# A change to a kernel

A Trainium2 kernel in raw Bass. Each change is traced through the code before it is run; then its result is given, and at the end why.

## The inputs

From the reference program:

~~~python
kernel_name = 'mk_gnn_preln_d2_gnn_r32_b4cbd6'
~~~

The reference program's inputs, by name, type and shape:

~~~text
x: float32 [50000, 256]
src: int32 [50000]
dst: int32 [50000]
edge_type_8: int32 [50000]
L0_gnn_weight: float32 [8, 256, 256]
L0_gnn_bias: float32 [256]
L1_gnn_W_self: float32 [256, 256]
L1_gnn_W_neigh: float32 [256, 256]
~~~

## The kernel

This version passes the check below.

~~~python
import concourse.bass as bass
from concourse import mybir
from contextlib import ExitStack
F32 = mybir.dt.float32
F16 = mybir.dt.float16
I32 = mybir.dt.int32
ALU = mybir.AluOpType
ACT = mybir.ActivationFunctionType
P = 128
D = 256
KC = D // P
N = 50000
NE = 50000
R = 8
TOPK = 32
B = 4
BE = B * P
TILES = 392
NB = TILES // B
NBT = 106
SLOTS = NBT * B
COLS = 512
NPAD = TILES * P
SPARE = NPAD
ROWS = NPAD + BE
LOW = 2048
LOWBITS = 11
EPS = 1e-5
NEG = -3.0e38
assert TILES * P >= N and (NE + R * (BE - 1)) // BE <= NBT and NB % 2 == 0 and NBT % 2 == 0
def pipeline(eng, nb, *parts):
    deepest = max(lag for _, lag in parts)
    first, last = 2 + deepest, nb - 3 + deepest % 2
    def step(i, t):
        for part, lag in parts:
            b = t - lag
            if i is not None:
                part(i * 2 + b, i + b // 2, b % 2)
            elif 0 <= b < nb:
                part(b, b // 2, b % 2)
    for t in range(first):
        step(None, t)
    with eng.Fori(0, (last + 1 - first) // 2) as i:
        step(i, first)
        step(i, first + 1)
    for t in range(last + 1, nb + deepest):
        step(None, t)
def wait_from(eng, sem, value, batch, first):
    if not isinstance(batch, int) or batch >= first:
        eng.wait_ge(sem, value)
class Steps:
    def __init__(self, sem, per):
        self.sem, self.per = sem, per
    def start(self, batch):
        self.base, self.k = batch * self.per, 0
    def mark(self, ins):
        ins.then_inc(self.sem, 1)
        self.k += 1
        assert self.k <= self.per
        return self.base + self.k
def graph_layers(nc, x, src, dst, etype, w_rel, bias, w_self, w_neigh, out):
    agg = nc.dram_tensor("agg", [ROWS, D], F32).ap()
    hs = nc.dram_tensor("hs", [NPAD, D], F32).ap()
    key0_rows = nc.dram_tensor("key0_rows", [SLOTS * P], F32).ap()
    key1_rows = nc.dram_tensor("key1_rows", [NPAD], F32).ap()
    low1_rows = nc.dram_tensor("low1_rows", [NPAD], F32).ap()
    ctx = ExitStack()
    with ctx:
        def sb(name, shape, dt=F32):
            return ctx.enter_context(nc.sbuf_tensor(name, shape, dt))
        def sem(name):
            return ctx.enter_context(nc.semaphore(name))
        def pair(name):
            return [sem(f"{name}_even"), sem(f"{name}_odd")]
        bank = [ctx.enter_context(nc.psum_tensor(f"bank{i}", [P, 512], F32)) for i in range(8)]
        iota_i = sb("iota_i", [P, COLS], I32)
        iota_f = sb("iota_f", [P, COLS])
        iota_h = sb("iota_h", [P, COLS], F16)
        part_i = sb("part_i", [P, 1], I32)
        part_f = sb("part_f", [P, 1])
        spare_i = sb("spare_i", [P, B], I32)
        spare_f = sb("spare_f", [P, B])
        ident = sb("ident", [P, P])
        ones = sb("ones", [P, COLS])
        before = sb("before", [P, P])
        upto = sb("upto", [P, BE])
        eps = sb("eps", [P, 1])
        bias2 = sb("bias2", [P, 2, D])
        w0 = sb("w0", [P, R, KC, D])
        w1 = sb("w1", [P, KC, 2 * D])
        NAMES = ("type", "src", "dst")
        raw = {n: sb(f"raw_{n}", [P, COLS // P, P], I32) for n in NAMES}
        rawf = {n: sb(f"rawf_{n}", [P, COLS // P, P]) for n in NAMES}
        tab = {n: sb(f"tab_{n}", [P, COLS]) for n in NAMES}
        lowrow = sb("lowrow", [P, COLS // P, P])
        src_i = sb("src_i", [P, COLS], I32)
        dst_i = sb("dst_i", [P, COLS], I32)
        tmp_i = sb("tmp_i", [P, COLS], I32)
        tmp_f = sb("tmp_f", [P, COLS])
        SLOT_TILE, SLOT_ROW, LOW7, HIGH7, VALUES, FIELDS = 0, 1, 2, 3, 4, 7
        fields = sb("fields", [P, COLS, FIELDS])
        def field(k):
            return fields[:, :, k]
        LOW_HIGH = slice(2, 4)
        node_high = sb("node_high", [P, COLS])
        scan = sb("scan", [P, R, TILES])
        mask = sb("mask", [P, TILES])
        pos = sb("pos", [P, COLS])
        tot = sb("tot", [P, R])
        cnt_i = sb("cnt_i", [P, R], I32)
        nbat = sb("nbat", [P, R])
        incl = sb("incl", [P, R])
        off = sb("off", [P, R])
        btype_f = sb("btype_f", [1, P])
        btype = sb("btype", [1, P], I32)
        key0 = sb("key0", [P, COLS])
        from0 = sb("from0", [P, COLS], I32)
        deg_lo = sb("deg_lo", [P, TILES], F16)
        deg_hi = sb("deg_hi", [P, TILES], F16)
        def two(name, shape, dt=F32):
            return [sb(f"{name}{p}", shape, dt) for p in range(2)]
        rows_in = two("rows_in", [P, B, D])
        h = two("h", [P, B, D])
        hT = two("hT", [P, KC, BE])
        msg = two("msg", [P, B * D])
        pick = [[sb(f"pick{p}{j}", [P, (j + 1) * P]) for j in range(B)] for p in range(2)]
        keyrow = two("keyrow", [P, BE])
        lowkey = two("lowkey", [P, BE])
        lowT = two("lowT", [P, BE], F16)
        gidx = two("gidx", [P, B], I32)
        sidx = two("sidx", [P, B], I32)
        keycol = two("keycol", [P, B])
        highcol = two("highcol", [P, B])
        seen = two("seen", [P, B])
        extra = two("extra", [P, B])
        stats = two("stats", [P, B, 6])
        mv = two("mv", [P, B, 2])
        std = two("std", [P, B])
        rstd = two("rstd", [P, B])
        shift = two("shift", [P, B])
        deg = two("deg", [P, B])
        minus_mean = two("minus_mean", [P, B])
        total_n = two("total_n", [P, B])
        squares = two("squares", [P, B])
        act_junk = sb("act_junk", [P, B, D])
        agg_in = two("agg_in", [P, B, D])
        x2 = two("x2", [P, B, D])
        self_sb = two("self_sb", [P, B, D])
        neigh = two("neigh", [P, B, D])
        top = two("top", [P, B, D])
        lowhigh = two("lowhigh", [P, B, 2])
        fields4 = two("fields4", [P, B, FIELDS])
        one_tile, one_high, one_row, one_low = ([t[:, :, :].bitcast(F16) for t in pair_]
                                                for pair_ in (x2, neigh, h, top))
        work = sb("work", [P, B, D])
        best = sb("best", [P, B, 8])
        junk = scan
        consts = sem("consts")
        raw_in = sem("raw_in")
        weights_in = sem("weights_in")
        own = sem("own")
        dve_ready = sem("dve_ready")
        pe_done = sem("pe_done")
        rawf_done = sem("rawf_done")
        key1_stored = sem("key1_stored")
        fields_done = sem("fields_done")
        row_hot = sem("row_hot")
        values_hot = sem("values_hot")
        hot = sem("hot")
        hot_used = sem("hot_used")
        keyT_done = sem("keyT_done")
        key0_stored = sem("key0_stored")
        btype_done = sem("btype_done")
        gathered0 = pair("gathered0")
        bias_in = sem("bias_in")
        agg_set = sem("agg_set")
        added0 = pair("added0")
        keys0_in = pair("keys0_in")
        staged0 = sem("staged0")
        node_hot = sem("node_hot")
        degrees0 = sem("degrees0")
        stats0 = sem("stats0")
        var0 = sem("var0")
        std0 = sem("std0")
        recip0 = sem("recip0")
        rstd0 = sem("rstd0")
        col0 = sem("col0")
        h0 = sem("h0")
        pick0 = sem("pick0")
        hTmm0 = sem("hTmm0")
        hT0 = sem("hT0")
        msgmm0 = sem("msgmm0")
        msg0 = sem("msg0")
        extra0 = sem("extra0")
        sidx0 = sem("sidx0")
        loaded = pair("loaded")
        relu_n = sem("relu_n")
        x2_done = sem("x2_done")
        sum_n = sem("sum_n")
        mean_n = sem("mean_n")
        var_n = sem("var_n")
        std_n = sem("std_n")
        recip_n = sem("recip_n")
        rstd_n = sem("rstd_n")
        h_n = sem("h_n")
        hTtr = sem("hTtr")
        hT_n = sem("hT_n")
        mm_n = sem("mm_n")
        neigh_n = sem("neigh_n")
        self_n = sem("self_n")
        topk_own = sem("topk_own")
        top_n = sem("top_n")
        y_n = sem("y_n")
        y_stored = pair("y_stored")
        top_stored = pair("top_stored")
        spare_set = sem("spare_set")
        gathered1 = pair("gathered1")
        added1 = pair("added1")
        keys1_in = pair("keys1_in")
        staged1 = sem("staged1")
        col1 = sem("col1")
        pick1 = sem("pick1")
        degmm = sem("degmm")
        deg_own = sem("deg_own")
        rdeg1 = sem("rdeg1")
        foldmm = sem("foldmm")
        msg1 = sem("msg1")
        extra1 = sem("extra1")
        sidx1 = sem("sidx1")
        DEG = 2
        agg_halves = agg.rearrange("(s p r f) d -> s p r (f d)", s=2, p=P, f=2)
        passed = sem("passed")
        def wait_alone(eng, sem, value):
            eng.wait_ge(sem, value)
            eng.sem_inc(passed, 1)
        def edge0_over(eng):
            for q in range(2):
                eng.wait_ge(added0[q], 16 * B * (NBT // 2))
        def node_over(eng):
            for q in range(2):
                eng.wait_ge(y_stored[q], 16 * (NB // 2))
                eng.wait_ge(top_stored[q], 16 * (NB // 2))
        block = ctx.enter_context(nc.Block())
        @block.sync
        def _(sp):
            full = NE // P
            for name, a in zip(NAMES, (etype, src, dst)):
                sp.wait_ge(consts, 1)
                c3 = (COLS // P - 1) * P
                sp.dma_start(raw[name][:, 0:3, :],
                             a[0:c3 * P].rearrange("(c r p) -> r c p", r=P, p=P)).then_inc(raw_in, 16)
                sp.dma_start(raw[name][0:full - c3, 3, :],
                             a[c3 * P:full * P].rearrange("(r p) -> r p", p=P)).then_inc(raw_in, 16)
                sp.dma_start(raw[name][full - c3:full - c3 + 1, 3, 0:NE - full * P],
                             a[full * P:NE].rearrange("(r p) -> r p", r=1)).then_inc(raw_in, 16)
            for k in range(2):
                sp.dma_start(bias2[:, k, :], bias.unsqueeze(0).to_broadcast([P, D])).then_inc(bias_in, 16)
            sp.wait_ge(bias_in, 32)
            bias2_row = bias2[:, :, :].rearrange("p k d -> p (k d)")
            for s in range(2):
                sp.dma_start(agg_halves[s], bias2_row.unsqueeze(1).to_broadcast([P, ROWS // (4 * P), 2 * D])
                             ).then_inc(agg_set, 16)
                sp.dma_start(out[SPARE + s * BE // 2:SPARE + (s + 1) * BE // 2, :].rearrange("(p k) d -> p (k d)", k=2),
                             bias2_row).then_inc(spare_set, 16)
            for r in range(R):
                sp.dma_start(w0[:, r, :, :], w_rel[r].rearrange("(c k) d -> k c d", c=KC)).then_inc(weights_in, 16)
            sp.dma_start(w1[:, :, 0:D], w_neigh.rearrange("(c k) d -> k c d", c=KC)).then_inc(weights_in, 16)
            sp.dma_start(w1[:, :, D:2 * D], w_self.rearrange("(c k) d -> k c d", c=KC)).then_inc(weights_in, 16)
            def store_rows(dram, tile, tiles, done):
                whole = tiles // P
                v = dram[0:whole * P * P].rearrange("(c r p) -> r c p", r=P, p=P)
                sp.dma_start(v, tile[:, 0:whole, :]).then_inc(done, 16)
                sp.dma_start(dram[whole * P * P:tiles * P].rearrange("(r p) -> r p", p=P),
                             tile[0:tiles - whole * P, whole, :]).then_inc(done, 16)
            sp.wait_ge(rawf_done, 1)
            store_rows(key1_rows, rawf["dst"], TILES, key1_stored)
            store_rows(low1_rows, lowrow, TILES, key1_stored)
            sp.wait_ge(keyT_done, 1)
            store_rows(key0_rows, rawf["src"], SLOTS, key0_stored)
            sp.wait_ge(key0_stored, 32)
            def load_keys0(b, r, p):
                wait_from(sp, pick0, b - 1, b, 2)
                sp.dma_start(keyrow[p][:, :], key0_rows[bass.ds(b * BE, BE)].unsqueeze(0).to_broadcast([P, BE])
                             ).then_inc(keys0_in[p], 16)
            pipeline(sp, NBT, (load_keys0, 0))
            edge0_over(sp)
            def load_nodes(b, r, p):
                wait_from(sp, x2_done, b - 1, b, 2)
                last = isinstance(b, int) and b == NB - 1
                parts = (N - (NB - 1) * BE) // B if last else P
                rows = x[(NB - 1) * BE:N, :] if last else x[bass.ds(b * BE, BE), :]
                sp.dma_start(rows_in[p][0:parts, :, :].rearrange("p j d -> p (j d)"),
                             rows.rearrange("(p j) d -> p (j d)", j=B)).then_inc(loaded[p], 16)
                sp.dma_start(agg_in[p][:, :, :].rearrange("p j d -> p (j d)"),
                             agg[bass.ds(b * BE, BE), :].rearrange("(p j) d -> p (j d)", j=B)).then_inc(loaded[p], 16)
            def store_y(b, r, p):
                sp.wait_ge(y_n, b + 1)
                sp.dma_start(out[bass.ds(b * BE, BE), :].rearrange("(p j) d -> p (j d)", j=B),
                             msg[p][:, :]).then_inc(y_stored[p], 16)
            def store_top(b, r, p):
                sp.wait_ge(top_n, b + 1)
                sp.dma_start(hs[bass.ds(b * BE, BE), :].rearrange("(p j) d -> p (j d)", j=B),
                             top[p][:, :, :].rearrange("p j d -> p (j d)")).then_inc(top_stored[p], 16)
            pipeline(sp, NB, (load_nodes, 0), (store_y, 3), (store_top, 4))
            node_over(sp)
            sp.wait_ge(key1_stored, 64)
            def load_keys1(b, r, p):
                wait_from(sp, pick1, b - 1, b, 2)
                for tile, rows in ((keyrow, key1_rows), (lowkey, low1_rows)):
                    sp.dma_start(tile[p][:, :], rows[bass.ds(b * BE, BE)].unsqueeze(0).to_broadcast([P, BE])
                                 ).then_inc(keys1_in[p], 16)
            pipeline(sp, NB, (load_keys1, 0))
            sp.wait_ge(spare_set, 32)
            for q in range(2):
                sp.wait_ge(added1[q], 16 * B * (NB // 2))
        @block.gpsimd
        def _(pool):
            last = COLS // P - 1
            nc.gpsimd.memset(raw["type"][:, last, :], R)
            nc.gpsimd.memset(raw["src"][:, last, :], 0)
            nc.gpsimd.memset(raw["dst"][:, last, :], N).then_inc(consts, 1)
            nc.gpsimd.memset(ident[:, :], 0.0)
            nc.gpsimd.memset(ones[:, :], 1.0)
            nc.gpsimd.memset(before[:, :], 1.0)
            nc.gpsimd.memset(upto[:, :], 1.0)
            nc.gpsimd.memset(eps[:, :], EPS)
            for q in range(2):
                nc.gpsimd.memset(rows_in[q][:, :, :], 0.0)
            nc.gpsimd.memset(pos[:, :], 0.0).then_inc(consts, 1)
            pool.wait_ge(consts, 2)
            nc.gpsimd.affine_select(out=ident[:, :], in_=ident[:, :], compare_op=ALU.not_equal, fill=1.0,
                                    base=0, pattern=[[-1, P]], channel_multiplier=1)
            nc.gpsimd.affine_select(out=before[:, :], in_=before[:, :], compare_op=ALU.is_ge, fill=0.0,
                                    base=-1, pattern=[[1, P]], channel_multiplier=-1)
            nc.gpsimd.affine_select(out=upto[:, BE - P:BE], in_=upto[:, BE - P:BE], compare_op=ALU.is_ge,
                                    fill=0.0, base=0, pattern=[[-1, P]], channel_multiplier=1)
            nc.gpsimd.iota(part_i[:, :], pattern=[[0, 1]], base=0, channel_multiplier=1)
            nc.gpsimd.iota(spare_i[:, :], pattern=[[P, B]], base=SPARE, channel_multiplier=1)
            nc.gpsimd.iota(iota_i[:, :], pattern=[[1, COLS]], base=0, channel_multiplier=0).then_inc(consts, 1)
            def gather0(b, r, p):
                wait_from(pool, h0, b - 1, b, 2)
                wait_alone(pool, staged0, b + 1)
                for j in range(B):
                    pool.indirect_dma_start(
                        out=rows_in[p][:, j, :], out_offset=None, in_=x[:, :],
                        in_offset=bass.IndirectOffsetOnAxis(ap=gidx[p][:, j:j + 1], axis=0),
                    ).then_inc(gathered0[p], 16)
            def add0(b, r, p):
                pool.wait_ge(msg0, b + 1)
                wait_from(pool, added0[1 - p], 16 * B * (r + p), b, 1)
                wait_alone(pool, sidx0, b + 1)
                for j in range(B):
                    pool.indirect_dma_start(
                        out=agg[:, :], out_offset=bass.IndirectOffsetOnAxis(ap=sidx[p][:, j:j + 1], axis=0),
                        in_=msg[p][:, j * D:(j + 1) * D], in_offset=None, compute_op=ALU.add,
                    ).then_inc(added0[p], 16)
            pool.wait_ge(agg_set, 32)
            pipeline(pool, NBT, (gather0, 0), (add0, 3))
            edge0_over(pool)
            def relu_agg(b, r, p):
                wait_alone(pool, loaded[p], 32 * (r + 1))
                nc.gpsimd.tensor_scalar_max(agg_in[p][:, :, :], agg_in[p][:, :, :], 0.0).then_inc(relu_n, 1)
            def residual(b, r, p):
                wait_from(pool, y_n, b - 1, b, 2)
                pool.wait_ge(relu_n, b + 1)
                nc.gpsimd.tensor_tensor(x2[p][:, :, :], rows_in[p][:, :, :], agg_in[p][:, :, :],
                                        ALU.add).then_inc(x2_done, 1)
            def add_self(b, r, p):
                pool.wait_ge(self_n, b + 1)
                wait_from(pool, y_stored[p], 16 * r, b, 2)
                pool.wait_ge(x2_done, b + 1)
                nc.gpsimd.tensor_tensor(msg[p][:, :].rearrange("p (j d) -> p j d", j=B), x2[p][:, :, :],
                                        self_sb[p][:, :, :], ALU.add).then_inc(y_n, 1)
            pipeline(pool, NB, (relu_agg, 0), (add_self, 2), (residual, 0))
            node_over(pool)
            pool.wait_ge(spare_set, 32)
            def gather1(b, r, p):
                wait_from(pool, foldmm, 2 * b - 2, b, 2)
                wait_alone(pool, staged1, b + 1)
                for j in range(B):
                    pool.indirect_dma_start(
                        out=rows_in[p][:, j, :], out_offset=None, in_=hs[:, :],
                        in_offset=bass.IndirectOffsetOnAxis(ap=gidx[p][:, j:j + 1], axis=0),
                    ).then_inc(gathered1[p], 16)
            def add1(b, r, p):
                wait_from(pool, added1[1 - p], 16 * B * (r + p), b, 1)
                pool.wait_ge(msg1, b + 1)
                wait_alone(pool, sidx1, b + 1)
                for j in range(B):
                    pool.indirect_dma_start(
                        out=out[:, :], out_offset=bass.IndirectOffsetOnAxis(ap=sidx[p][:, j:j + 1], axis=0),
                        in_=msg[p][:, j * D:(j + 1) * D], in_offset=None, compute_op=ALU.add,
                    ).then_inc(added1[p], 16)
            pipeline(pool, NB, (gather1, 0), (add1, 3))
        @block.vector
        def _(dve):
            count = [0]
            def link(ins):
                count[0] += 1
                ins.then_inc(own, 1)
                dve.wait_ge(own, count[0])
            v = nc.vector
            dve.wait_ge(consts, 3)
            v.tensor_copy(iota_f[:, :], iota_i[:, :])
            v.tensor_copy(iota_h[:, :], iota_i[:, :])
            v.tensor_copy(part_f[:, :], part_i[:, :])
            link(v.tensor_copy(spare_f[:, :], spare_i[:, :]))
            dve.wait_ge(raw_in, 16 * 9)
            for n in NAMES:
                link(v.tensor_copy(rawf[n][:, :, :], raw[n][:, :, :]))
            link(v.tensor_scalar(raw["type"][:, :, :], raw["dst"][:, :, :], P - 1, None, ALU.bitwise_and))
            link(v.tensor_copy(lowrow[:, :, :], raw["type"][:, :, :]))
            v.memset(key0[:, SLOTS:COLS], float(N)).then_inc(rawf_done, 1)
            for k, n in enumerate(NAMES):
                dve.wait_ge(pe_done, k + 1)
                link(v.tensor_copy(tab[n][:, :], bank[k][:, :]))
            v.tensor_copy(src_i[:, :], tab["src"][:, :])
            link(v.tensor_copy(dst_i[:, :], tab["dst"][:, :]))
            for whole, table in ((src_i, field(VALUES)), (dst_i, field(VALUES + 1))):
                link(v.tensor_scalar(tmp_i[:, :], whole[:, :], LOW - 1, None, ALU.bitwise_and))
                link(v.tensor_copy(table, tmp_i[:, :]))
            high_parts = field(VALUES + 2)
            link(v.tensor_scalar(tmp_i[:, :], src_i[:, :], LOWBITS, None, ALU.arith_shift_right))
            link(v.tensor_scalar(high_parts, tmp_i[:, :], 32.0, 1024.0, ALU.mult, ALU.add))
            link(v.tensor_scalar(tmp_i[:, :], dst_i[:, :], LOWBITS, None, ALU.arith_shift_right))
            link(v.tensor_tensor(high_parts, high_parts, tmp_i[:, :], ALU.add))
            link(v.tensor_scalar(tmp_i[:, :], dst_i[:, :], P - 1, None, ALU.bitwise_and))
            link(v.tensor_copy(field(LOW7), tmp_i[:, :]))
            link(v.tensor_scalar(tmp_i[:, :], dst_i[:, :], 7, None, ALU.arith_shift_right))
            v.tensor_copy(field(HIGH7), tmp_i[:, :])
            link(v.tensor_copy(node_high[:, :], tmp_i[:, :]))
            for r in range(R):
                link(v.tensor_scalar(mask[:, :], tab["type"][:, 0:TILES], float(r), None, ALU.is_equal))
                link(v.tensor_tensor_scan(scan[:, r, :], ones[:, 0:TILES], mask[:, :], 0.0, ALU.mult, ALU.add))
                link(v.tensor_copy(tot[:, r:r + 1], scan[:, r, TILES - 1:TILES]))
            v.memset(btype_f[:, :], 0.0).then_inc(dve_ready, 1)
            dve.wait_ge(pe_done, 4)
            before_me, total = bank[3][:, 0:R], bank[4][:, 0:R]
            link(v.tensor_scalar(cnt_i[:, :], total, float(BE - 1), None, ALU.add))
            link(v.tensor_scalar(cnt_i[:, :], cnt_i[:, :], 9, None, ALU.arith_shift_right))
            link(v.tensor_copy(nbat[:, :], cnt_i[:, :]))
            link(v.tensor_tensor_scan(incl[:, :], ones[:, 0:R], nbat[:, :], 0.0, ALU.mult, ALU.add))
            link(v.tensor_tensor(off[:, :], incl[:, :], nbat[:, :], ALU.subtract))
            link(v.scalar_tensor_tensor(off[:, :], off[:, :], float(BE), before_me, ALU.mult, ALU.add))
            for r in range(R):
                link(v.tensor_scalar(mask[:, :], tab["type"][:, 0:TILES], float(r), None, ALU.is_equal))
                link(v.scalar_tensor_tensor(tmp_f[:, 0:TILES], scan[:, r, :], off[:, r:r + 1], mask[:, :],
                                            ALU.add, ALU.mult))
                link(v.tensor_tensor(pos[:, 0:TILES], pos[:, 0:TILES], tmp_f[:, 0:TILES], ALU.add))
            link(v.tensor_scalar(tmp_i[:, :], pos[:, :], -1.0, None, ALU.add))
            link(v.tensor_scalar(src_i[:, :], tmp_i[:, :], P - 1, None, ALU.bitwise_and))
            link(v.tensor_copy(field(SLOT_ROW), src_i[:, :]))
            link(v.tensor_scalar(tmp_i[:, :], tmp_i[:, :], 7, None, ALU.arith_shift_right))
            link(v.tensor_copy(field(SLOT_TILE), tmp_i[:, :]))
            link(v.tensor_copy(src_i[:, :], tab["src"][:, :]))
            for r in range(R - 1):
                link(v.scalar_tensor_tensor(btype_f[:, :], iota_f[0:1, 0:P], incl[0:1, r:r + 1], btype_f[:, :],
                                            ALU.is_ge, ALU.add))
            v.tensor_copy(btype[:, :], btype_f[:, :]).then_inc(btype_done, 1)
            def one_hots(b, r, p):
                wait_from(dve, hot_used, b - 1, b, 2)
                v.tensor_copy(fields4[p][:, :, :], fields[:, bass.ds(b * B, B), :]).then_inc(fields_done, 1)
                dve.wait_ge(fields_done, b + 1)
                for j in range(B):
                    f = [fields4[p][:, j, k:k + 1] for k in range(FIELDS)]
                    v.tensor_scalar(one_low[p][:, j, 0:P], iota_h[:, 0:P], f[SLOT_ROW], None,
                                    ALU.is_equal).then_inc(row_hot, 1)
                    v.tensor_scalar(one_row[p][:, j, 0:P], iota_h[:, 0:P], f[SLOT_ROW], f[VALUES], ALU.is_equal,
                                    ALU.mult)
                    last = v.tensor_scalar(one_tile[p][:, j, 0:SLOTS], iota_h[:, 0:SLOTS], f[SLOT_TILE], None,
                                           ALU.is_equal)
                last.then_inc(hot, 1)
            pipeline(dve, NB, (one_hots, 0))
            dve.wait_ge(hot_used, NB)
            m = [bank[k][:, 0:SLOTS] for k in range(3)]
            s = slice(0, SLOTS)
            link(v.tensor_copy(tmp_i[:, s], m[2]))
            link(v.tensor_scalar(dst_i[:, s], tmp_i[:, s], 31, None, ALU.bitwise_and))
            link(v.tensor_copy(tmp_f[:, s], dst_i[:, s]))
            v.memset(from0[:, SLOTS:COLS], 0)
            link(v.scalar_tensor_tensor(from0[:, s], tmp_f[:, s], float(LOW), m[1], ALU.mult, ALU.add))
            link(v.tensor_scalar(dst_i[:, s], tmp_i[:, s], 1023, 5, ALU.bitwise_and, ALU.arith_shift_right))
            link(v.tensor_copy(tmp_f[:, s], dst_i[:, s]))
            link(v.scalar_tensor_tensor(key0[:, s], tmp_f[:, s], float(LOW), m[0], ALU.mult, ALU.add))
            link(v.tensor_scalar(tmp_f[:, s], m[2], 0.5, float(N), ALU.is_lt, ALU.mult))
            link(v.tensor_tensor(key0[:, s], key0[:, s], tmp_f[:, s], ALU.add))
            v.tensor_copy(tmp_f[:, 0:1], key0[:, 0:1]).then_inc(dve_ready, 1)
            dve.wait_ge(pe_done, 5)
            v.tensor_copy(rawf["src"][:, :, :], bank[4][:, :].rearrange("p (c q) -> p c q", q=P)
                          ).then_inc(keyT_done, 1)
            def picks(p, done):
                for j in reversed(range(B)):
                    last = v.scalar_tensor_tensor(pick[p][j][:, :], keyrow[p][:, 0:(j + 1) * P],
                                                  keycol[p][:, j:j + 1], upto[:, (B - 1 - j) * P:BE],
                                                  ALU.is_equal, ALU.mult, accum_out=seen[p][:, j:j + 1])
                last.then_inc(done, 1)
            def targets(b, p, picked, extra_sem, done):
                dve.wait_ge(picked, b + 1)
                v.scalar_tensor_tensor(extra[p][:, :], seen[p][:, :], 1.5, spare_f[:, :], ALU.is_gt,
                                       ALU.mult).then_inc(extra_sem, 1)
                dve.wait_ge(extra_sem, b + 1)
                v.tensor_tensor(sidx[p][:, :], extra[p][:, :], keycol[p][:, :], ALU.max).then_inc(done, 1)
            def statistics(b, p, source, stats_sem, var_sem):
                for j in range(B):
                    last = v.bn_stats(stats[p][:, j, :], source[p][:, j, :])
                last.then_inc(stats_sem, 1)
                wait_alone(dve, stats_sem, b + 1)
                for j in range(B):
                    last = v.bn_aggr(mv[p][:, j, :], stats[p][:, j, :])
                last.then_inc(var_sem, 1)
            def scales(b, p, std_sem, recip_sem, done):
                dve.wait_ge(std_sem, b + 1)
                v.reciprocal(rstd[p][:, :], std[p][:, :]).then_inc(recip_sem, 1)
                dve.wait_ge(recip_sem, b + 1)
                v.scalar_tensor_tensor(shift[p][:, :], mv[p][:, :, 0], -1.0, rstd[p][:, :], ALU.mult,
                                       ALU.mult).then_inc(done, 1)
            for b in range(2):
                v.tensor_copy(gidx[b][:, :], from0[:, b * B:(b + 1) * B]).then_inc(staged0, 1)
            def edge0_front(b, r, p):
                wait_from(dve, sidx0, b - 1, b, 2)
                v.tensor_copy(lowhigh[p][:, :, :], fields[:, bass.ds(b * B, B), LOW_HIGH])
                v.tensor_copy(keycol[p][:, :], key0[:, bass.ds(b * B, B)]).then_inc(col0, 1)
                dve.wait_ge(keys0_in[p], 16 * (r + 1))
                dve.wait_ge(col0, b + 1)
                picks(p, pick0)
                wait_from(dve, degrees0, b - 1, b, 2)
                for j in range(B):
                    v.tensor_scalar(one_low[p][:, j, 0:P], iota_h[:, 0:P], lowhigh[p][:, j, 0:1], None, ALU.is_equal)
                    last = v.tensor_scalar(one_high[p][:, j, 0:TILES], iota_h[:, 0:TILES], lowhigh[p][:, j, 1:2],
                                           None, ALU.is_equal)
                last.then_inc(node_hot, 1)
                dve.wait_ge(gathered0[p], 16 * B * (r + 1))
                v.tensor_copy(gidx[p][:, :], from0[:, bass.ds(b * B + 2 * B, B)]).then_inc(staged0, 1)
                statistics(b, p, rows_in, stats0, var0)
                scales(b, p, std0, recip0, rstd0)
            def edge0_back(b, r, p):
                wait_from(dve, added0[p], 16 * B * r, b, 2)
                targets(b, p, pick0, extra0, sidx0)
            pipeline(dve, NBT, (edge0_front, 0), (edge0_back, 1))
            edge0_over(dve)
            dve.wait_ge(degrees0, NBT)
            t_ = slice(0, TILES)
            link(v.tensor_copy(tmp_i[:, t_], bank[DEG][:, t_]))
            link(v.tensor_scalar(dst_i[:, t_], tmp_i[:, t_], LOW - 1, None, ALU.bitwise_and))
            link(v.tensor_copy(deg_lo[:, :], dst_i[:, t_]))
            link(v.tensor_tensor(deg_hi[:, :], tmp_i[:, t_], deg_lo[:, :], ALU.subtract))
            steps = Steps(topk_own, 2 * (TOPK // 8) * 2)
            def node_front(b, r, p):
                dve.wait_ge(std_n, b + 1)
                v.reciprocal(rstd[p][:, :], std[p][:, :]).then_inc(recip_n, 1)
                dve.wait_ge(recip_n, b + 1)
                v.tensor_tensor(shift[p][:, :], minus_mean[p][:, :], rstd[p][:, :], ALU.mult).then_inc(rstd_n, 1)
            def node_top(b, r, p):
                halves = [range(0, B // 2), range(B // 2, B)]
                ready = [None, None]
                steps.start(b)
                for k in range(TOPK // 8):
                    for half in range(2):
                        if k == 0:
                            wait_alone(dve, neigh_n, b + 1)
                        else:
                            wait_alone(dve, topk_own, ready[half])
                        for j in halves[half]:
                            last = v.max(best[:, j, :], (work if k else neigh[p])[:, j, :])
                        ready[half] = steps.mark(last)
                    for half in range(2):
                        wait_alone(dve, topk_own, ready[half])
                        for j in halves[half]:
                            last = v.match_replace(work[:, j, :], best[:, j, :],
                                                   (work if k else neigh[p])[:, j, :], NEG)
                        ready[half] = steps.mark(last)
                wait_from(dve, top_stored[p], 16 * r, b, 2)
                for half in range(2):
                    dve.wait_ge(topk_own, ready[half])
                    for j in halves[half]:
                        last = v.scalar_tensor_tensor(top[p][:, j, :], work[:, j, :], NEG, neigh[p][:, j, :],
                                                      ALU.is_equal, ALU.mult)
                last.then_inc(top_n, 1)
            pipeline(dve, NB, (node_front, 0), (node_top, 2))
            node_over(dve)
            for b in range(2):
                v.tensor_copy(gidx[b][:, :], src_i[:, b * B:(b + 1) * B]).then_inc(staged1, 1)
            degs = Steps(deg_own, 2)
            def edge1_front(b, r, p):
                wait_from(dve, sidx1, b - 1, b, 2)
                v.tensor_copy(highcol[p][:, :], node_high[:, bass.ds(b * B, B)])
                v.tensor_copy(keycol[p][:, :], tab["dst"][:, bass.ds(b * B, B)]).then_inc(col1, 1)
                dve.wait_ge(keys1_in[p], 32 * (r + 1))
                wait_from(dve, foldmm, 2 * b - 2, b, 2)
                v.tensor_scalar(lowT[p][:, :], lowkey[p][:, :], part_f[:, 0:1], None, ALU.is_equal)
                dve.wait_ge(col1, b + 1)
                picks(p, pick1)
            def edge1_back(b, r, p):
                dve.wait_ge(gathered1[p], 16 * B * (r + 1))
                v.tensor_copy(gidx[p][:, :], src_i[:, bass.ds(b * B + 2 * B, B)]).then_inc(staged1, 1)
                dve.wait_ge(degmm, b + 1)
                degs.start(b)
                for j in range(B):
                    last = v.scalar_tensor_tensor(junk[:, j, :], iota_f[:, 0:TILES], highcol[p][:, j:j + 1],
                                                  bank[j][:, 0:TILES], ALU.is_equal, ALU.mult,
                                                  accum_out=deg[p][:, j:j + 1])
                dve.wait_ge(deg_own, degs.mark(last))
                dve.wait_ge(deg_own, degs.mark(v.tensor_scalar_max(deg[p][:, :], deg[p][:, :], 1.0)))
                wait_from(dve, msg1, b - 1, b, 2)
                v.reciprocal(rstd[p][:, :], deg[p][:, :]).then_inc(rdeg1, 1)
                wait_from(dve, added1[p], 16 * B * r, b, 2)
                targets(b, p, pick1, extra1, sidx1)
            pipeline(dve, NB, (edge1_front, 0), (edge1_back, 1))
        @block.scalar
        def _(act):
            def normalise(b, p, source, var_sem, std_sem, rstd_sem, done):
                act.wait_ge(var_sem, b + 1)
                nc.scalar.activation(std[p][:, :], mv[p][:, :, 1], ACT.Sqrt, bias=eps[:, 0:1]).then_inc(std_sem, 1)
                act.wait_ge(rstd_sem, b + 1)
                for j in range(B):
                    last = nc.scalar.activation(h[p][:, j, :], source[p][:, j, :], ACT.Relu,
                                                bias=shift[p][:, j:j + 1], scale=rstd[p][:, j:j + 1])
                last.then_inc(done, 1)
            def value_rows(b, r, p):
                wait_from(act, hot_used, b - 1, b, 2)
                for j in range(B):
                    act.wait_ge(row_hot, b * B + j + 1)
                    for k in range(1, 3):
                        last = nc.scalar.activation(one_row[p][:, j, k * P:(k + 1) * P], one_low[p][:, j, 0:P],
                                                    ACT.Copy, scale=fields4[p][:, j, VALUES + k:VALUES + k + 1])
                last.then_inc(values_hot, 1)
            pipeline(act, NB, (value_rows, 0))
            def edge0_front(b, r, p):
                normalise(b, p, rows_in, var0, std0, rstd0, h0)
            def edge0_turned(b, r, p):
                wait_from(act, msgmm0, 2 * b - 2, b, 2)
                act.wait_ge(hTmm0, b + 1)
                for c in range(KC):
                    last = nc.scalar.copy(hT[p][:, c, :], bank[c][:, :])
                last.then_inc(hT0, 1)
            def edge0_back(b, r, p):
                wait_from(act, added0[p], 16 * B * r, b, 2)
                for half in range(2):
                    act.wait_ge(msgmm0, 2 * b + half + 1)
                    last = nc.scalar.copy(msg[p][:, half * 512:(half + 1) * 512], bank[4 + 2 * p + half][:, :])
                last.then_inc(msg0, 1)
            pipeline(act, NBT, (edge0_turned, 1), (edge0_front, 0), (edge0_back, 1))
            edge0_over(act)
            def node_stats(b, r, p):
                act.wait_ge(x2_done, b + 1)
                for j in range(B):
                    last = nc.scalar.activation(act_junk[:, j, :], x2[p][:, j, :], ACT.Copy,
                                                accum_out=total_n[p][:, j:j + 1])
                last.then_inc(sum_n, 1)
                act.wait_ge(sum_n, b + 1)
                nc.scalar.mul(minus_mean[p][:, :], total_n[p][:, :], -1.0 / D).then_inc(mean_n, 1)
                act.wait_ge(mean_n, b + 1)
                for j in range(B):
                    last = nc.scalar.activation(act_junk[:, j, :], x2[p][:, j, :], ACT.Square,
                                                bias=minus_mean[p][:, j:j + 1],
                                                accum_out=squares[p][:, j:j + 1])
                last.then_inc(var_n, 1)
                act.wait_ge(var_n, b + 1)
                nc.scalar.activation(std[p][:, :], squares[p][:, :], ACT.Sqrt, bias=eps[:, 0:1],
                                     scale=1.0 / D).then_inc(std_n, 1)
            def node_front(b, r, p):
                act.wait_ge(rstd_n, b + 1)
                for j in range(B):
                    last = nc.scalar.activation(h[p][:, j, :], x2[p][:, j, :], ACT.Relu,
                                                bias=shift[p][:, j:j + 1], scale=rstd[p][:, j:j + 1])
                last.then_inc(h_n, 1)
            def node_back(b, r, p):
                wait_from(act, top_n, b - 1, b, 2)
                wait_from(act, y_n, b - 1, b, 2)
                for j in range(B):
                    act.wait_ge(mm_n, b * B + j + 1)
                    last = nc.scalar.copy(self_sb[p][:, j, :], bank[4 + j][:, D:2 * D])
                last.then_inc(self_n, 1)
                for j in range(B):
                    last = nc.scalar.copy(neigh[p][:, j, :], bank[4 + j][:, 0:D])
                last.then_inc(neigh_n, 1)
            def node_turned(b, r, p):
                act.wait_ge(hTtr, b + 1)
                for c in range(KC):
                    last = nc.scalar.copy(hT[p][:, c, :], bank[KC * p + c][:, :])
                last.then_inc(hT_n, 1)
            pipeline(act, NB, (node_front, 1), (node_back, 2), (node_turned, 1), (node_stats, 0))
            node_over(act)
            def edge1_back(b, r, p):
                wait_from(act, added1[p], 16 * B * r, b, 2)
                act.wait_ge(rdeg1, b + 1)
                for j in range(B):
                    if j % 2 == 0:
                        act.wait_ge(foldmm, 2 * b + j // 2 + 1)
                    last = nc.scalar.activation(msg[p][:, j * D:(j + 1) * D],
                                                bank[4 + 2 * p + j // 2][:, (j % 2) * D:(j % 2 + 1) * D],
                                                ACT.Copy, scale=rstd[p][:, j:j + 1])
                last.then_inc(msg1, 1)
            pipeline(act, NB, (edge1_back, 0))
        @block.tensor
        def _(pe):
            mm = nc.tensor.matmul
            pe.wait_ge(consts, 3)
            pe.wait_ge(rawf_done, 1)
            for k, n in enumerate(NAMES):
                for c in range(COLS // P):
                    last = nc.tensor.transpose(bank[k][:, c * P:(c + 1) * P], rawf[n][:, c, :], ident[:, :])
                last.then_inc(pe_done, 1)
            pe.wait_ge(dve_ready, 1)
            mm(bank[3][:, 0:R], before[:, :], tot[:, :], start=True, stop=True)
            mm(bank[4][:, 0:R], ones[:, 0:P], tot[:, :], start=True, stop=True).then_inc(pe_done, 1)
            def collect(b, r, p):
                pe.wait_ge(hot, b + 1)
                pe.wait_ge(values_hot, b + 1)
                for j in range(B):
                    first = isinstance(b, int) and b == 0 and j == 0
                    final = isinstance(b, int) and b == NB - 1 and j == B - 1
                    for k in range(3):
                        last = mm(bank[k][:, 0:SLOTS], one_row[p][:, j, k * P:(k + 1) * P], one_tile[p][:, j, 0:SLOTS],
                           start=first, stop=final)
                last.then_inc(hot_used, 1)
            pipeline(pe, NB, (collect, 0))
            pe.wait_ge(dve_ready, 2)
            for c in range(COLS // P):
                last = nc.tensor.transpose(bank[4][:, c * P:(c + 1) * P], key0[:, c * P:(c + 1) * P], ident[:, :])
            last.then_inc(pe_done, 1)
            pe.wait_ge(weights_in, 16 * (R + 2))
            pe.wait_ge(btype_done, 1)
            pe.wait_ge(keyT_done, 1)
            def edge0_fold(b, r, p):
                pe.wait_ge(h0, b + 1)
                pe.wait_ge(pick0, b + 1)
                wait_from(pe, hT0, b, b, 1)
                for c in range(KC):
                    for j in reversed(range(B)):
                        last = mm(bank[c][:, 0:(j + 1) * P], h[p][:, j, c * P:(c + 1) * P],
                                  pick[p][j][:, :], start=(j == B - 1), stop=(j == 0))
                last.then_inc(hTmm0, 1)
                pe.wait_ge(node_hot, b + 1)
                for j in range(B):
                    last = mm(bank[DEG][:, 0:TILES], one_low[p][:, j, 0:P], one_high[p][:, j, 0:TILES],
                              start=isinstance(b, int) and b == 0 and j == 0,
                              stop=isinstance(b, int) and b == NBT - 1 and j == B - 1)
                last.then_inc(degrees0, 1)
            def edge0_product(b, r, p):
                rel = nc.tensor.value_load(btype[0:1, bass.ds(b, 1)], min_val=0, max_val=R - 1)
                wait_from(pe, msg0, b - 1, b, 2)
                pe.wait_ge(hT0, b + 1)
                for j in range(B):
                    for c in range(KC):
                        last = mm(bank[4 + 2 * p + j // 2][:, (j % 2) * D:(j % 2 + 1) * D],
                                  hT[p][:, c, j * P:(j + 1) * P],
                                  w0[:, bass.ds(rel, 1), c, :].rearrange("k r d -> k (r d)"),
                                  start=(c == 0), stop=(c == KC - 1))
                    if j % 2:
                        last.then_inc(msgmm0, 1)
            pipeline(pe, NBT, (edge0_fold, 0), (edge0_product, 0))
            edge0_over(pe)
            def node_turn(b, r, p):
                pe.wait_ge(h_n, b + 1)
                for c in range(KC):
                    for j in range(B):
                        last = nc.tensor.transpose(bank[KC * p + c][:, j * P:(j + 1) * P],
                                                   h[p][:, j, c * P:(c + 1) * P], ident[:, :])
                last.then_inc(hTtr, 1)
            def node_product(b, r, p):
                pe.wait_ge(hT_n, b + 1)
                wait_from(pe, neigh_n, b, b, 1)
                for j in range(B):
                    for c in range(KC):
                        last = mm(bank[4 + j][:, :], hT[p][:, c, j * P:(j + 1) * P], w1[:, c, :],
                                  start=(c == 0), stop=(c == KC - 1))
                    last.then_inc(mm_n, 1)
            pipeline(pe, NB, (node_turn, 0), (node_product, 0))
            node_over(pe)
            def edge1_degree(b, r, p):
                pe.wait_ge(pick1, b + 1)
                wait_from(pe, rdeg1, b, b, 1)
                for j in range(B):
                    mm(bank[j][:, 0:TILES], lowT[p][:, j * P:(j + 1) * P], deg_lo[:, :], start=True, stop=False)
                    last = mm(bank[j][:, 0:TILES], lowT[p][:, j * P:(j + 1) * P], deg_hi[:, :], start=False,
                              stop=True)
                last.then_inc(degmm, 1)
            def edge1_fold(b, r, p):
                pe.wait_ge(gathered1[p], 16 * B * (r + 1))
                wait_from(pe, msg1, b - 1, b, 2)
                for i in range(B):
                    for j in range(i, B):
                        last = mm(bank[4 + 2 * p + i // 2][:, (i % 2) * D:(i % 2 + 1) * D],
                                  pick[p][j][:, i * P:(i + 1) * P], rows_in[p][:, j, :],
                                  start=(j == i), stop=(j == B - 1))
                    if i % 2:
                        last.then_inc(foldmm, 1)
            pipeline(pe, NB, (edge1_fold, 1), (edge1_degree, 0))
_INS = ["x", "src", "dst", "edge_type_8", "L0_gnn_weight", "L0_gnn_bias", "L1_gnn_W_self", "L1_gnn_W_neigh"]
def kernel(**inputs):
    import numpy as _np
    import concourse.bacc as _bacc
    from concourse import mybir as _mybir
    from concourse.bass_utils import run_bass_kernel_spmd as _run
    nc = _bacc.Bacc("TRN2", target_bir_lowering=False, num_devices=1)
    arrays, args = {}, []
    for name in _INS:
        a = _np.ascontiguousarray(inputs[name])
        arrays[f"in_{name}"] = a
        args.append(nc.dram_tensor(f"in_{name}", a.shape, _mybir.dt.from_np(a.dtype), kind="ExternalInput").ap())
    args.append(nc.dram_tensor("out_rows", (ROWS, D), F32, kind="ExternalOutput").ap())
    graph_layers(nc, *args)
    r = _run(nc, [arrays], core_ids=[0])
    return r.results[0]["out_rows"][:N]
~~~

## The check

Each version is built for the chip and then run in the instruction-level simulator with its race detector on. The run must end, and the outputs must be finite and agree with the reference within bounds. A version can fail by a data race, a semaphore race, a deadlock, NaN or inf, wrong values, a read of memory that it has not written, or a refusal by the build. The simulator fills memory that was never written with NaN and refuses most reads of bytes that still belong to an earlier tile.

## Change 1, to the kernel above

~~~diff
--- before.py
+++ after.py
@@ -520,6 +520,7 @@
                 wait_from(dve, sidx0, b - 1, b, 2)
                 v.tensor_copy(lowhigh[p][:, :, :], fields[:, bass.ds(b * B, B), LOW_HIGH])
                 v.tensor_copy(keycol[p][:, :], key0[:, bass.ds(b * B, B)]).then_inc(col0, 1)
+                wait_from(dve, hTmm0, b - 1, b, 2)
                 dve.wait_ge(keys0_in[p], 16 * (r + 1))
                 dve.wait_ge(col0, b + 1)
                 picks(p, pick0)
@@ -608,14 +609,6 @@
             pipeline(dve, NB, (edge1_front, 0), (edge1_back, 1))
         @block.scalar
         def _(act):
-            def normalise(b, p, source, var_sem, std_sem, rstd_sem, done):
-                act.wait_ge(var_sem, b + 1)
-                nc.scalar.activation(std[p][:, :], mv[p][:, :, 1], ACT.Sqrt, bias=eps[:, 0:1]).then_inc(std_sem, 1)
-                act.wait_ge(rstd_sem, b + 1)
-                for j in range(B):
-                    last = nc.scalar.activation(h[p][:, j, :], source[p][:, j, :], ACT.Relu,
-                                                bias=shift[p][:, j:j + 1], scale=rstd[p][:, j:j + 1])
-                last.then_inc(done, 1)
             def value_rows(b, r, p):
                 wait_from(act, hot_used, b - 1, b, 2)
                 for j in range(B):
@@ -625,8 +618,16 @@
                                                     ACT.Copy, scale=fields4[p][:, j, VALUES + k:VALUES + k + 1])
                 last.then_inc(values_hot, 1)
             pipeline(act, NB, (value_rows, 0))
+            def normalise(b, p, source, rstd_sem, done):
+                act.wait_ge(rstd_sem, b + 1)
+                for j in range(B):
+                    last = nc.scalar.activation(h[p][:, j, :], source[p][:, j, :], ACT.Relu,
+                                                bias=shift[p][:, j:j + 1], scale=rstd[p][:, j:j + 1])
+                last.then_inc(done, 1)
             def edge0_front(b, r, p):
-                normalise(b, p, rows_in, var0, std0, rstd0, h0)
+                act.wait_ge(var0, b + 1)
+                nc.scalar.activation(std[p][:, :], mv[p][:, :, 1], ACT.Sqrt, bias=eps[:, 0:1]).then_inc(std0, 1)
+                normalise(b, p, rows_in, rstd0, h0)
             def edge0_turned(b, r, p):
                 wait_from(act, msgmm0, 2 * b - 2, b, 2)
                 act.wait_ge(hTmm0, b + 1)
@@ -639,7 +640,7 @@
                     act.wait_ge(msgmm0, 2 * b + half + 1)
                     last = nc.scalar.copy(msg[p][:, half * 512:(half + 1) * 512], bank[4 + 2 * p + half][:, :])
                 last.then_inc(msg0, 1)
-            pipeline(act, NBT, (edge0_turned, 1), (edge0_front, 0), (edge0_back, 1))
+            pipeline(act, NBT, (edge0_front, 0), (edge0_turned, 1), (edge0_back, 1))
             edge0_over(act)
             def node_stats(b, r, p):
                 act.wait_ge(x2_done, b + 1)
@@ -659,18 +660,15 @@
                 nc.scalar.activation(std[p][:, :], squares[p][:, :], ACT.Sqrt, bias=eps[:, 0:1],
                                      scale=1.0 / D).then_inc(std_n, 1)
             def node_front(b, r, p):
-                act.wait_ge(rstd_n, b + 1)
-                for j in range(B):
-                    last = nc.scalar.activation(h[p][:, j, :], x2[p][:, j, :], ACT.Relu,
-                                                bias=shift[p][:, j:j + 1], scale=rstd[p][:, j:j + 1])
-                last.then_inc(h_n, 1)
-            def node_back(b, r, p):
-                wait_from(act, top_n, b - 1, b, 2)
+                normalise(b, p, x2, rstd_n, h_n)
+            def node_self(b, r, p):
                 wait_from(act, y_n, b - 1, b, 2)
                 for j in range(B):
                     act.wait_ge(mm_n, b * B + j + 1)
                     last = nc.scalar.copy(self_sb[p][:, j, :], bank[4 + j][:, D:2 * D])
                 last.then_inc(self_n, 1)
+            def node_neigh(b, r, p):
+                wait_from(act, top_n, b - 1, b, 2)
                 for j in range(B):
                     last = nc.scalar.copy(neigh[p][:, j, :], bank[4 + j][:, 0:D])
                 last.then_inc(neigh_n, 1)
@@ -679,7 +677,7 @@
                 for c in range(KC):
                     last = nc.scalar.copy(hT[p][:, c, :], bank[KC * p + c][:, :])
                 last.then_inc(hT_n, 1)
-            pipeline(act, NB, (node_front, 1), (node_back, 2), (node_turned, 1), (node_stats, 0))
+            pipeline(act, NB, (node_self, 2), (node_front, 1), (node_neigh, 2), (node_turned, 1), (node_stats, 0))
             node_over(act)
             def edge1_back(b, r, p):
                 wait_from(act, added1[p], 16 * B * r, b, 2)
~~~

### Trace

1. The hunks, in the diff's order.
   - Vector `edge0_front`: adds `wait_from(dve, hTmm0, b - 1, b, 2)` before `picks`. It touches semaphore hTmm0 and guards pick[p].
   - Scalar: `normalise` moves below value_rows and loses its Sqrt and var/std parameters.
   - Scalar `edge0_front`: now holds the var0 wait and the Sqrt incrementing std0, then calls `normalise`.
   - Scalar edge0 pipeline: order changes from turned(1), front(0), back(1) to front(0), turned(1), back(1). It touches h, hT, banks 0 and 1, h0, hT0.
   - Scalar `node_front`: calls `normalise(b, p, x2, rstd_n, h_n)`.
   - `node_back`: split into node_self (y_n wait, mm_n waits, self_sb, self_n) and node_neigh (top_n wait, neigh, neigh_n), on banks 4..7.
   - Node pipeline: now self(2), front(1), neigh(2), turned(1), stats(0).

2. Names and operands. `normalise` takes (b, p, source, rstd_sem, done). Both callers give five arguments, and the definition precedes them. The edge instruction sequence within one front is identical: wait var0, Sqrt on mv[:, :, 1] to std, wait rstd0, four Relu, h0. No tensor, bank or operand is new.

3. pick[p] under the new edge order. DVE `picks(b)` overwrites what PE fold(b-2) reads. In the old order, DVE step b-1 waited std0 >= b in `scales`. That Sqrt(b-1) followed turned(b-2), whose `act.wait_ge(hTmm0, b + 1)` meant hTmm0 >= b-1. In the new order Sqrt(b-1) follows only turned(b-3), hence hTmm0 >= b-2, which covers fold(b-3). Is pick[0] at b=2 then open against fold(0)? The sidx0 and keys0_in waits depend on DVE and DMA, not on fold(b-2), and the degrees0 wait comes after `picks`. The added line gives hTmm0 >= 1 at b=2, >= 49 at b=50 and >= 104 at b=105. Fold increments hTmm0 once, on its last pick matmul, and the Trainium skill states that matmuls complete in program order. The hole made by the reorder is exactly filled.

4. h[p] in edge0. Front(b) overwrites h[p], read by fold(b-2). Turned(b-2) ran at ACT step b-1 and waited hTmm0 >= b-1. For b=2, turned(0) at step 1 waits hTmm0 >= 1, before front(2). For b=105, turned(103) waits 104. Closed, with one batch less slack than before.

5. Banks 0 and 1, and hT. Fold(b) writes banks 0 and 1 only after hT0 >= b, that is after turned(b-1) has read them. The moved h0 no longer implies that, but PE has its own wait: `wait_from(pe, hT0, b, b, 1)`. hT[p] is written by turned(b) after msgmm0 >= 2b-2, so product(b-2) is finished. Banks 4..7 keep msg0 >= b-1 on PE and the msgmm0 waits on ACT. The degree matmuls write bank 2, which no ACT copy touches.

6. Small edge0 buffers. DVE writes rstd[p] and shift[p] at b after std0 >= b+1. That Sqrt(b) follows the Relus of front(b-2) on the strict FIFO of ScalarE. mv[p] was read by Sqrt(b-2), whose std0 the DVE met in step b-2. std[p] is rewritten after var0 >= b+1, a DVE increment later than the reciprocal of b-2, whose recip0 was awaited. rows_in[p] is regathered after h0 >= b-1, which still marks front(b-2).

7. Can edge0 deadlock? ACT front(b) now comes before turned(b-1).
   - It needs DVE step b, which needs hTmm0 >= b-1, fold(b-2). Fold(b-2) needs h0 >= b-1, pick0 >= b-1 and hT0 >= b-2; turned(b-3) supplies the last in ACT step b-2.
   - degrees0 >= b-1 comes from that same PE step. Product(b-2) is not ahead of it.
   - Gather(b) needs h0 >= b-1 and staged0 >= b+1, the latter given at DVE step b-2. On the pool queue add(b-4) precedes it, needing msg0 >= b-3 from ACT back(b-4), step b-3, and sidx0 from an earlier DVE step.
   - The first trips: front(0) runs, then front(1) without turned(0). DVE at b=1 has no new wait, so front(1) completes and turned(0) finds hTmm0 >= 1.
   - The last: step 106 does only turned(105) and back(105), after fold(105), which needed hT0 >= 105 from turned(104) in step 105. No cycle.

8. Pipeline bounds. For edge0, deepest 1 gives first 3, last 104 and 51 double trips. For nodes, deepest 2 gives first 4, last 95 and 46 trips. Reordering does not alter them. Both t=3 and a batch offset of 3 keep parity p=1, so the Fori path waits with b-1 correctly.

9. Node: the split of node_back. In step t, self(t-2) waits mm_n up to 4(t-2)+4. Neigh(t-2) has no mm_n wait, but follows self(t-2) on the same engine, so banks 4..7 are complete. At t=2 self waits 1..4, and front(1) comes between. Can PE overwrite the D-column half in that gap? Product(t-1) waits `neigh_n` >= t-1, which neigh(t-2) alone supplies, after the self reads. PE turn(t-1) may run meanwhile, but writes banks 0..3 only.

10. Waits moved by the split. self_sb[p] was read by add_self(b-2): self keeps y_n >= b-1. neigh[p] was read by node_top(b-2): neigh keeps top_n >= b-1. Each reader has its guard. Dropping top_n before self loses nothing, because node_top never reads self_sb.

11. Other node buffers.
   - hT[p]: turned(b), step b+1, follows self(b-1), whose mm_n wait covers product(b-2).
   - h[p]: front(b) follows turned(b-2), which waited hTtr >= b-1.
   - Banks KC*p+c: turn(b) needs h_n >= b+1, issued after turned(b-2).
   - x2[p]: residual(b) waits y_n >= b-1; add_self(b-2) needed self_n >= b-1, and self(b-2) in step b follows front(b-2) in step b-1 and stats(b-2).
   - minus_mean[p] and std[p]: stats(b) follows front(b-2), which awaited rstd_n >= b-1.
   - rstd[p]: DVE front(b) awaits std_n from stats(b), after front(b-2).

12. Node deadlock. Self(t-2) heads the step and needs product(t-2), which needs hT_n >= t-1 and neigh_n >= t-2, both from ACT step t-1. Its y_n >= t-3 needs add_self(t-4), fed by self(t-4). Neigh(t-2) needs node_top(t-4), in DVE step t-2 after its front(t-2), fed by stats(t-2) in ACT step t-2. Front(t-1) needs DVE front(t-1), fed by stats(t-1) from step t-1. All point backwards; steps 98 and 99 drain the same way.

13. Phase ends. edge0_over and node_over stay. The last msg stores follow product(105), after the degree matmuls on PE, so node writes over the aliases neigh and top stay ordered. Weighing: no fault was found. The riskiest new access is the DVE write of pick[p] at b, whose old indirect guard vanished; the added hTmm0 wait closes it. The forecast is a pass.

Verdict before the run: it passes the check (chance of passing: 95 in 100).

### Result

The version passed the check.

## Why change 1 passed

A near version failed with a data race:

~~~text
RaceCondition: Single-core race (core 0)
WRITE(pick03) without proper synchronization with prior op READ(pick03) which is PE instruction #1199, but this WRITE is only synchronized with PE instructions through #1194.
Prior Instruction I-3342 :  PE Matmult out=[dt.float32@bank1_set:[[512, 128], [1, 512]]] in=[dt.float32@pick03_set:[[512, 128], [1, 512]], dt.float32@h0_set+896:[[1024, 128], [1, 128]]] start_tensor_calc=True stop_tensor_calc=False tile_size=(128, 128) tile_position=(0, 0) 
[cut]
~~~

From that version to this one:

~~~diff
--- before.py
+++ after.py
@@ -521,4 +521,5 @@
                 v.tensor_copy(lowhigh[p][:, :, :], fields[:, bass.ds(b * B, B), LOW_HIGH])
                 v.tensor_copy(keycol[p][:, :], key0[:, bass.ds(b * B, B)]).then_inc(col0, 1)
+                wait_from(dve, hTmm0, b - 1, b, 2)
                 dve.wait_ge(keys0_in[p], 16 * (r + 1))
                 dve.wait_ge(col0, b + 1)
~~~

The new order `(edge0_front, 0), (edge0_turned, 1)` could most easily have broken `pick[p]`, which DVE `picks` rewrites in batch b while the PE fold of batch b-2 may still read it. In the earlier kernel the guard was indirect: DVE in step b-1 waited std0 for batch b-1, and that Sqrt came after `edge0_turned` of b-2 with `act.wait_ge(hTmm0, b + 1)`. The reorder leaves only turned(b-3) before that Sqrt. The line `wait_from(dve, hTmm0, b - 1, b, 2)` restores the bound directly, since hTmm0 rises on the fold's last pick matmul.

The near version lacks only this line. Its message names a WRITE of pick03 against PE #1199, a matmul reading `pick03` and `h0_set+896` into bank1. The offset is 3*256+128, so this is the c=1, j=3 matmul of an even batch. PE matmuls and transposes before the first fold count 12+2+98*12+4 = 1194, the number up to which the write was synchronised. Likely, then, this was fold(0) against the picks of batch 2.

The deciding rule comes from the code and the message: a reused buffer whose last reader is another engine needs a wait that covers that reader. The Trainium skill adds that matmuls complete in program order. The chip was not run.

The trace in hindsight. Step 3 decided it: it found the lost path through std0 and closed it with the added hTmm0 wait, 1 at b=2 and 104 at b=105. The near run confirms that hole.

One clause in step 5 is false as worded: "bank 2, which no ACT copy touches". `node_turned` copies `bank[KC * p + c]`, which is bank 2 at p=1, c=0. The clause holds within edge0, where ACT copies banks 0, 1 and 4 to 7, so the finding stands.

The pass agrees with steps 7 and 12 that no deadlock arises in the simulator, and with steps 9 to 11 on the split of `node_back`.

To carry over. When the parts of an engine's software pipeline are reordered, look for buffers on other engines that were guarded only through that order, and check that a wait, direct or indirect, still covers the last reader of the reused slot.
